# Graph attention layer followed by a top-2 mixture-of-experts feed-forward layer

A Trainium2 kernel in raw Bass, and a series of changes to it. Each change is traced through the code, then its result is given.

Each engine runs its own program in one block, and only semaphores order the engines against one another. The first phase walks groups of four graphs through a software pipeline: the vector and scalar engines form layer-norm statistics, gpsimd normalises and prepares the mask, the tensor engine makes projections, scores and transposes in eight PSUM banks, and the scalar engine evacuates banks and takes exponentials. A short serial section then routes the graphs, counted by `route_dve`, `route_pe` and `route_act`, and writes expert offsets that gpsimd and the tensor engine load into registers. The last phase picks two experts per graph, runs both matmuls with a Gelu between them, adds the weighted results and the bias to `xl_res`, normalises, and stores `x_res`. `run_steps` unrolls the ends of a pipeline and loops over its middle two steps at a time.

## The inputs

The reference program's inputs, by name, type and shape:

~~~text
x: float32 [64, 128, 128]
adj: float32 [64, 128, 128]
L0_gnn_Wv: float32 [128, 128]
L0_gnn_bv: float32 [128]
L0_gnn_Wk: float32 [128, 128]
L0_gnn_bk: float32 [128]
L0_gnn_Wq: float32 [128, 128]
L0_gnn_bq: float32 [128]
L0_gnn_Wo: float32 [128, 128]
L0_gnn_bo: float32 [128]
L0_ffn_Wr: float32 [128, 8]
L0_ffn_br: float32 [8]
L0_ffn_W1: float32 [8, 128, 256]
L0_ffn_b1: float32 [8, 256]
L0_ffn_W2: float32 [8, 256, 128]
L0_ffn_b2: float32 [8, 128]
L0_ffn_gamma: float32 [128]
L0_ffn_beta: float32 [128]
~~~

## The kernel

This version passes the check below.

~~~python
from contextlib import ExitStack
import concourse.bass as bass
from concourse import mybir
F32 = mybir.dt.float32
I32 = mybir.dt.int32
U32 = mybir.dt.uint32
ALU = mybir.AluOpType
ACT = mybir.ActivationFunctionType
AX = mybir.AxisListType
P = 128
G = 4
TOP = 2
NEG = 9000000000000000.0
LN_EPS = 1e-5
RSQRT_MAGIC = float(0x5F3759DF)
NEWTONS = 3
CHAIN1 = 4
CHAIN2 = 4 + 3 * NEWTONS
CAPACITY_FACTOR = 1.25
def wait(engine, semaphore, value):
    if not isinstance(value, int) or value > 0:
        engine.wait_ge(semaphore, value)
def after(engine, semaphore, i, value=1):
    if not isinstance(i, int):
        engine.wait_ge(semaphore, value)
def run_steps(engine, body, first, loop_from, loop_to, end):
    for s in range(first, loop_from):
        body(0, s)
    with engine.Fori(loop_from // 2, loop_to // 2) as i:
        body(i, 0)
        body(i, 1)
    for s in range(loop_to, end):
        body(0, s)
def build(nc, x, adj, Wv, bv, Wk, bk, Wq, bq, Wo, bo, Wr, br, W1, b1, W2, b2, gamma, beta, out):
    GRAPHS, NODES, D = x.shape
    E, _, FF = W1.shape
    FC = FF // P
    GROUPS = GRAPHS // G
    GD = G * D
    W1C = FF + FC
    CAPACITY = float(-(-GRAPHS * NODES * CAPACITY_FACTOR // E))
    assert NODES == P and D == P and FF % P == 0 and GRAPHS % (2 * G) == 0
    def live(g):
        return not isinstance(g, int) or 0 <= g < GROUPS
    def chained(s):
        return live(s + 2) or live(s - 3)
    def ln_columns(s):
        return 0 if live(s + 2) else G, 2 * G if live(s - 3) else G
    bias2_dram = nc.dram_tensor("bias2_scratch", (GRAPHS, D), F32).ap()
    ctx = ExitStack()
    with ctx:
        def sb(name, shape, dt=F32):
            return ctx.enter_context(nc.sbuf_tensor(name, shape, dt))
        def bank(name):
            return ctx.enter_context(nc.psum_tensor(name, [P, GD], F32))
        def sem(name):
            return ctx.enter_context(nc.semaphore(name))
        x_res = sb("x_res", [P, GRAPHS * D])
        xl_res = sb("xl_res", [P, GRAPHS * D])
        xlT_res = sb("xlT_res", [P, GRAPHS * P])
        b2bc = sb("b2bc", [P, GRAPHS * D])
        w1_sb = sb("w1_sb", [P, E * W1C])
        w1v = w1_sb[:, :].rearrange("p (e c) -> p e c", e=E)
        w2_sb = sb("w2_sb", [P, E * FC * D])
        wq_sb, wk_sb, wv_sb, wo_sb = (sb(n, [P, D]) for n in ("wq_sb", "wk_sb", "wv_sb", "wo_sb"))
        wr_sb = sb("wr_sb", [P, E])
        bo_bc = sb("bo_bc", [P, D])
        gamma_bc = sb("gamma_bc", [P, D])
        beta_bc = sb("beta_bc", [P, D])
        br_bc = sb("br_bc", [GRAPHS, E])
        b2_sb = sb("b2_sb", [E, D])
        NROWS = 3 + E * FC
        bias_rows = sb("bias_rows", [NROWS, P])
        bias_cols = sb("bias_cols", [P, 3])
        ident = sb("ident", [P, P])
        ones = sb("ones", [P, W1C])
        adj_sb = sb("adj_sb", [P, 2, GD])
        xn = sb("xn", [P, 2, GD])
        xnT = sb("xnT", [P, GD])
        qT = sb("qT", [P, GD])
        kT = sb("kT", [P, GD])
        vT = sb("vT", [P, GD])
        vw = sb("vw", [P, 2, GD])
        neg_mask = sb("neg_mask", [P, GD])
        score = sb("score", [P, GD])
        prob = sb("prob", [P, GD])
        probT = sb("probT", [P, GD])
        rel = sb("rel", [P, GD])
        xl = sb("xl", [P, 2, GD])
        neg_max = sb("neg_max", [P, 2, G])
        den = sb("den", [P, 2, G])
        rden = sb("rden", [P, 2, G])
        mean_sum = sb("mean_sum", [P, GRAPHS])
        stats = sb("stats", [P, 2, 2 * G, 6])
        mv = sb("mv", [P, 2, 2 * G, 2])
        neg_mean = sb("neg_mean", [P, 2, 2 * G])
        rstd = sb("rstd", [P, 2, 2 * G])
        var_eps = sb("var_eps", [P, 2 * G])
        halved = sb("halved", [P, 2 * G], I32)
        guess = sb("guess", [P, 2 * G], I32)
        log_var = sb("log_var", [P, 2 * G])
        rough = sb("rough", [P, 2 * G])
        newton_y = sb("newton_y", [P, 2 * G])
        newton_t = sb("newton_t", [P, 2 * G])
        rt = sb("rt", [GRAPHS, 16, E])
        r1 = sb("r1", [GRAPHS, 16])
        top_at = sb("top_at", [GRAPHS, E], U32)
        picked = sb("picked", [GRAPHS, 2 * TOP])
        picked_diag = sb("picked_diag", [GRAPHS, 2 * TOP, GRAPHS])
        w_bc = sb("w_bc", [P, TOP, GRAPHS])
        w1_at = sb("w1_at", [1, GRAPHS * TOP], I32)
        w2_at = sb("w2_at", [1, GRAPHS * TOP], I32)
        iota_e = sb("iota_e", [GRAPHS, E])
        denseT = sb("denseT", [E, GRAPHS])
        bias2 = sb("bias2", [GRAPHS, D])
        w1_pick = sb("w1_pick", [P, G, TOP, W1C])
        hT = sb("hT", [P, G, TOP * FC * P])
        neg_mr = sb("neg_mr", [P, G])
        b_p, b_t, b_s, b_y, b_q, b_k, b_v, b_w = (bank("bank_" + n) for n in "ptsyqkvw")
        h_banks, y_banks = (b_q, b_k, b_p, b_y), (b_v, b_w, b_s, b_t)
        x_in = [sem(f"x_in{n}") for n in range(2)]
        adj_in = [sem(f"adj_in{n}") for n in range(2)]
        qkv_w_in, wo_in, rows_in, late_w_in, w1_in, w2_in = (
            sem(n) for n in ("qkv_w_in", "wo_in", "rows_in", "late_w_in", "w1_in", "w2_in"))
        zeroed, ident_ready, const_ready = sem("zeroed"), sem("ident_ready"), sem("const_ready")
        cols_in_psum, cols_ready = sem("cols_in_psum"), sem("cols_ready")
        stats1_done, stats2_done = sem("stats1_done"), sem("stats2_done")
        centred = [sem("xn_centred"), sem("xl_centred")]
        ln_chain, log_ready, guess_ready, ln_ready = (
            sem("ln_chain"), sem("log_ready"), sem("guess_ready"), sem("ln_ready"))
        xn_ready, xnT_in_psum, xnT_ready = sem("xn_ready"), sem("xnT_in_psum"), sem("xnT_ready")
        q_in_psum, k_in_psum, v_in_psum = sem("q_in_psum"), sem("k_in_psum"), sem("v_in_psum")
        q_ready, k_ready, v_ready = sem("q_ready"), sem("k_ready"), sem("v_ready")
        vw_in_psum, vw_ready = sem("vw_in_psum"), sem("vw_ready")
        scores_in_psum, scores_masked = sem("scores_in_psum"), sem("scores_masked")
        neg_mask_ready, score_ready, max_ready = (
            sem("neg_mask_ready"), sem("score_ready"), sem("max_ready"))
        prob_ready, probT_in_psum, probT_ready = (
            sem("prob_ready"), sem("probT_in_psum"), sem("probT_ready"))
        rden_ready, y_in_psum, rel_ready, x1_ready = (
            sem("rden_ready"), sem("y_in_psum"), sem("rel_ready"), sem("x1_ready"))
        xl_ready, xlT_in_psum, xlT_ready, mean_done = (
            sem("xl_ready"), sem("xlT_in_psum"), sem("xlT_ready"), sem("mean_done"))
        xl_saved = [sem(f"xl_saved{n}") for n in range(2)]
        route_pe, route_dve, route_act = sem("route_pe"), sem("route_dve"), sem("route_act")
        experts_ready = sem("experts_ready")
        bias2_ready, bias2_out = sem("bias2_ready"), sem("bias2_out")
        bias2_in = [sem(f"bias2_in{n}") for n in range(2)]
        w1_picked, h_in_psum, gelu_done, e_in_psum = (
            sem("w1_picked"), sem("h_in_psum"), sem("gelu_done"), sem("e_in_psum"))
        res_ready = sem("group_res_ready")
        z0_done, z_done, zstats_done = sem("z0_done"), sem("z_done"), sem("zstats_done")
        ln2_chain, ln2_ready, unit_ready = (
            sem("ln2_chain"), sem("group_ln2_ready"), sem("group_unit_ready"))
        scaled, shifted, final_ready, out_done = (
            sem("group_scaled"), sem("group_shifted"), sem("group_final_ready"), sem("out_done"))
        def group(tensor, g):
            return tensor[:, bass.ds(g * GD, GD)]
        def graph(tensor, b):
            return tensor[:, bass.ds(b * D, D)]
        def places(engine, table, first, graphs, stride):
            at = table[0:1, bass.ds(first * TOP, graphs * TOP)]
            _, values = nc.values_load_multi_w_load_instructions(
                at, engines=[engine], min_val=0, max_val=(E - 1) * stride,
                skip_runtime_bounds_check_because="top-2 of E experts")
            return values
        def by_graph(ap):
            return ap.rearrange("p (g n) -> p g n", g=G)
        def repeat(ap, times):
            return ap.unsqueeze(1).broadcast_to([ap.shape[0], times, ap.shape[1]])
        block = ctx.enter_context(nc.Block())
        @block.sync
        def _(sp):
            x_v = x.rearrange("b n d -> n b d")
            adj_v = adj.rearrange("b n m -> n b m")
            def load_x(i):
                for n in range(2):
                    wait(sp, x_in[n], 16 * i)
                    after(sp, x_in[n], i, 16)
                    sp.dma_start(by_graph(group(x_res, 2 * i + n)),
                                 x_v[:, bass.ds((2 * i + n) * G, G), :]).then_inc(x_in[n], 16)
            def load_adj(i):
                for n in range(2):
                    g = 2 * i + n
                    wait(sp, adj_in[n], 16 * i)
                    wait(sp, neg_mask_ready, g - 1)
                    wait(sp, scores_masked, g - 1)
                    after(sp, adj_in[n], i, 16)
                    sp.dma_start(by_graph(adj_sb[:, n, :]),
                                 adj_v[:, bass.ds(g * G, G), :]).then_inc(adj_in[n], 16)
            load_x(0)
            load_adj(0)
            load_x(1)
            sp.dma_start(wo_sb[:, :], Wo).then_inc(wo_in, 16)
            sp.dma_start(bo_bc[:, :], bo.unsqueeze(0).broadcast_to([P, D])).then_inc(wo_in, 16)
            load_x(2)
            load_adj(1)
            sp.dma_start(wr_sb[:, :], Wr).then_inc(late_w_in, 16)
            sp.dma_start(br_bc[:, :], br.unsqueeze(0).broadcast_to([GRAPHS, E])).then_inc(late_w_in, 16)
            sp.dma_start(b2_sb[:, :], b2).then_inc(late_w_in, 16)
            for dst, src in ((gamma_bc, gamma), (beta_bc, beta)):
                sp.dma_start(dst[:, :], src.unsqueeze(0).broadcast_to([P, D])).then_inc(late_w_in, 16)
            with sp.Fori(2, GROUPS // 2 - 1) as i:
                load_x(i + 1)
                load_adj(i)
            load_adj(GROUPS // 2 - 1)
            sp.dma_start(w1v[:, :, 0:FF], W1.rearrange("e d f -> d e f")).then_inc(w1_in, 16)
            sp.dma_start(w2_sb[:, :].rearrange("p (e c d) -> p e c d", e=E, c=FC),
                         W2.rearrange("e (c p) d -> p e c d", p=P)).then_inc(w2_in, 16)
            sp.wait_ge(bias2_ready, 1)
            sp.dma_start(bias2_dram, bias2[:, :]).then_inc(bias2_out, 16)
            sp.wait_ge(bias2_out, 16)
            bias2_v = bias2_dram.rearrange("(g b) d -> g (b d)", b=G)
            def load_bias2(i):
                for n in range(2):
                    wait(sp, bias2_in[n], 16 * i)
                    after(sp, bias2_in[n], i, 16)
                    sp.dma_start(group(b2bc, 2 * i + n), bias2_v[bass.ds(2 * i + n, 1), :]
                                 .broadcast_to([P, GD])).then_inc(bias2_in[n], 16)
            load_bias2(0)
            with sp.Fori(1, GROUPS // 2) as i:
                load_bias2(i)
            out_v = out.rearrange("b n d -> n b d")
            def store(g):
                sp.wait_ge(final_ready, g + 1)
                after(sp, final_ready, g)
                sp.dma_start(out_v[:, bass.ds(g * G, G), :],
                             by_graph(group(x_res, g))).then_inc(out_done, 16)
            with sp.Fori(0, GROUPS) as g:
                store(g)
            sp.wait_ge(out_done, 16 * GROUPS)
        @block.gpsimd
        def _(pool):
            nc.gpsimd.memset(ident[:, :], 0.0).then_inc(zeroed, 1)
            nc.gpsimd.memset(ones[:, :], 1.0).then_inc(const_ready, 1)
            nc.gpsimd.iota(iota_e[:, :], pattern=[[1, E]], base=0, channel_multiplier=0,
                           allow_small_or_imprecise_dtypes=True).then_inc(const_ready, 1)
            pool.wait_ge(zeroed, 1)
            nc.gpsimd.affine_select(out=ident[:, :], in_=ident[:, :], compare_op=ALU.not_equal,
                                    fill=1.0, base=0, pattern=[[-1, P]],
                                    channel_multiplier=1).then_inc(ident_ready, 1)
            for dst, src in ((wq_sb, Wq), (wk_sb, Wk), (wv_sb, Wv)):
                pool.dma_start(dst[:, :], src).then_inc(qkv_w_in, 16)
            def normalise(dst, g, par, ln, ready):
                def each(ap):
                    return ap[:, par, ln * G:(ln + 1) * G].unsqueeze(2).broadcast_to([P, G, D])
                nc.gpsimd.tensor_tensor(by_graph(dst), by_graph(group(x_res, g)), each(neg_mean),
                                        ALU.add).then_inc(centred[ln], 1)
                wait(pool, centred[ln], g + 1)
                nc.gpsimd.tensor_tensor(by_graph(dst), by_graph(dst), each(rstd),
                                        ALU.mult).then_inc(ready, 1)
            def step(i, c):
                s = 2 * i + c
                g = s + 1
                if live(g):
                    wait(pool, ln_ready, g + 1)
                    wait(pool, xnT_in_psum, g - 1)
                    normalise(xn[:, (c + 1) % 2, :], g, (c + 1) % 2, 0, xn_ready)
                g = s - 1
                if live(g):
                    wait(pool, scores_masked, g + 1)
                    wait(pool, neg_mask_ready, g + 1)
                    nc.gpsimd.tensor_tensor(score[:, :], score[:, :], neg_mask[:, :],
                                            ALU.add).then_inc(score_ready, 1)
                if live(s):
                    pool.wait_ge(adj_in[c % 2], 16 * (i + c // 2 + 1))
                    wait(pool, score_ready, s)
                g = s - 3
                if live(g):
                    wait(pool, ln_ready, g + 6)
                    wait(pool, xlT_in_psum, g - 1)
                    wait(pool, xl_saved[(c + 1) % 2], 16 * (i + (c - 3) // 2))
                    normalise(xl[:, (c + 1) % 2, :], g, c % 2, 1, xl_ready)
                g = s
                if live(g):
                    nc.gpsimd.tensor_scalar(neg_mask[:, :], adj_sb[:, c % 2, :], -1.0, NEG,
                                            ALU.add, ALU.mult).then_inc(neg_mask_ready, 1)
            run_steps(pool, step, -1, 6, 14, GROUPS + 3)
            pool.wait_ge(experts_ready, 1)
            pool.wait_ge(w1_in, 16)
            pool.wait_ge(cols_ready, 2)
            def pick(g, j, at):
                b = g * G + j
                wait(pool, gelu_done, b - G + 1)
                for k in range(TOP):
                    last = nc.gpsimd.tensor_tensor(w1_pick[:, j, k, :],
                                                   w1_sb[:, bass.ds(at[j * TOP + k], W1C)],
                                                   ones[:, :], ALU.mult)
                last.then_inc(w1_picked, 1)
            def residual(i, c):
                g = 2 * i + c
                pool.wait_ge(bias2_in[c], 16 * (i + 1))
                after(pool, bias2_in[c], i, 16)
                nc.gpsimd.tensor_tensor(group(xl_res, g), group(xl_res, g), group(b2bc, g),
                                        ALU.add).then_inc(res_ready, 1)
            def group_step(i, c):
                at = places(mybir.EngineType.Pool, w1_at, (2 * i + c) * G, G, W1C)
                for j in range(G):
                    pick(2 * i + c, j, at)
                if isinstance(i, int) and i == c == 0:
                    for n in range(2):
                        pool.wait_ge(xl_saved[n], 16 * (GROUPS // 2))
                residual(i, c)
            run_steps(pool, group_step, 0, 2, GROUPS, GROUPS)
        @block.scalar
        def _(act):
            nc.scalar.preload_act_table_set("natural_log_exp_and_others")
            for n, src in enumerate((bq, bk, bv)):
                act.dma_start(bias_rows[n:n + 1, :], src.unsqueeze(0)).then_inc(rows_in, 16)
            act.dma_start(bias_rows[3:NROWS, :],
                          b1.rearrange("e (c p) -> (e c) p", p=P)).then_inc(rows_in, 16)
            def relu_of(dst, src, n, ready):
                nc.scalar.activation(dst[:, :], src[:, :], ACT.Relu,
                                     bias=bias_cols[:, n:n + 1]).then_inc(ready, 1)
            def step(i, c):
                s = 2 * i + c
                g = s
                if live(g):
                    act.wait_ge(xnT_in_psum, g + 1)
                    wait(act, v_in_psum, g)
                    nc.scalar.activation(xnT[:, :], b_t[:, :], ACT.Copy).then_inc(xnT_ready, 1)
                g = s - 2
                if live(g):
                    act.wait_ge(probT_in_psum, g + 1)
                    wait(act, y_in_psum, g)
                    nc.scalar.activation(probT[:, :], b_p[:, :], ACT.Copy).then_inc(probT_ready, 1)
                if chained(s):
                    lo, hi = ln_columns(s)
                    act.wait_ge(ln_chain, CHAIN1 * (s + 2) + 2)
                    wait(act, ln_ready, s + 2)
                    nc.scalar.activation(log_var[:, lo:hi], var_eps[:, lo:hi],
                                         ACT.Ln).then_inc(log_ready, 1)
                    act.wait_ge(log_ready, s + 3)
                    nc.scalar.activation(rough[:, lo:hi], log_var[:, lo:hi], ACT.Exp,
                                         scale=-0.5).then_inc(guess_ready, 1)
                g = s - 4
                if live(g):
                    act.wait_ge(xlT_in_psum, g + 1)
                    nc.scalar.activation(group(xlT_res, g), b_t[:, :],
                                         ACT.Copy).then_inc(xlT_ready, 1)
                    act.wait_ge(xl_ready, g + 1)
                    act.dma_start(group(xl_res, g),
                                  xl[:, c % 2, :]).then_inc(xl_saved[c % 2], 16)
                g = s
                if live(g):
                    act.wait_ge(q_in_psum, g + 1)
                    if isinstance(g, int) and g == 0:
                        act.wait_ge(cols_ready, 1)
                    wait(act, scores_in_psum, g)
                    relu_of(qT, b_q, 0, q_ready)
                g = s - 2
                if live(g):
                    act.wait_ge(y_in_psum, g + 1)
                    act.wait_ge(rden_ready, g + 1)
                    wait(act, x1_ready, g)
                    for j in range(G):
                        last = nc.scalar.activation(rel[:, j * D:(j + 1) * D],
                                                    b_y[:, j * D:(j + 1) * D], ACT.Relu,
                                                    scale=rden[:, c % 2, j:j + 1])
                    last.then_inc(rel_ready, 1)
                g = s
                if live(g):
                    act.wait_ge(k_in_psum, g + 1)
                    relu_of(kT, b_k, 1, k_ready)
                    act.wait_ge(v_in_psum, g + 1)
                    wait(act, vw_in_psum, g)
                    relu_of(vT, b_v, 2, v_ready)
                g = s - 1
                if live(g):
                    act.wait_ge(max_ready, g + 1)
                    wait(act, probT_in_psum, g)
                    wait(act, rden_ready, g - 1)
                    for j in range(G):
                        last = nc.scalar.activation(
                            prob[:, j * P:(j + 1) * P], score[:, j * P:(j + 1) * P], ACT.Exp,
                            bias=neg_max[:, (c + 1) % 2, j:j + 1],
                            accum_out=den[:, (c + 1) % 2, j:j + 1])
                    last.then_inc(prob_ready, 1)
            run_steps(act, step, -2, 6, 12, GROUPS + 4)
            act.wait_ge(route_dve, 2)
            nc.scalar.activation(rt[:, 1, :], rt[:, 0, :], ACT.Exp, bias=r1[:, 0:1],
                                 accum_out=r1[:, 1:2]).then_inc(route_act, 1)
            act.wait_ge(route_dve, 9)
            nc.scalar.activation(rt[:, 5, :], rt[:, 4, :], ACT.Exp, bias=r1[:, 3:4],
                                 accum_out=r1[:, 4:5]).then_inc(route_act, 1)
            act.wait_ge(route_dve, 14)
            nc.scalar.activation(r1[:, 7:8], r1[:, 6:7], ACT.Exp).then_inc(route_act, 1)
            nc.scalar.preload_act_table(ACT.Gelu)
            def gelu(g, j):
                b = g * G + j
                act.wait_ge(h_in_psum, b + 1)
                wait(act, e_in_psum, b - G + 1)
                for k in range(TOP):
                    for f in range(FC):
                        at = (k * FC + f) * P
                        last = nc.scalar.activation(
                            hT[:, j, at:at + P], h_banks[j][:, at:at + P], ACT.Gelu,
                            bias=w1_pick[:, j, k, FF + f:FF + f + 1])
                last.then_inc(gelu_done, 1)
            def unit(g, j):
                if j == 0:
                    wait(act, ln2_ready, g + 1)
                last = nc.scalar.activation(graph(xl_res, g * G + j), graph(xl_res, g * G + j),
                                            ACT.Identity, scale=rstd[:, 0, j:j + 1],
                                            bias=neg_mr[:, j:j + 1])
                if j == G - 1:
                    last.then_inc(unit_ready, 1)
            def group_step(g, gelus, units):
                for j in range(G):
                    if gelus:
                        gelu(g, j)
                    if units and j >= 2:
                        unit(g - 2, 2 * j - 4)
                        unit(g - 2, 2 * j - 3)
            group_step(0, True, False)
            group_step(1, True, False)
            with act.Fori(2, GROUPS) as g:
                group_step(g, True, True)
            group_step(GROUPS, False, True)
            group_step(GROUPS + 1, False, True)
        @block.vector
        def _(dve):
            def rsqrt_op(n, chain, base, lo, hi, dst, ready):
                v, t, y = var_eps[:, lo:hi], newton_t[:, lo:hi], newton_y[:, lo:hi]
                dve.wait_ge(chain, base + n + 1)
                if n == 0:
                    op = nc.vector.tensor_scalar(halved[:, lo:hi], v.bitcast(I32), 1, None,
                                                 ALU.logical_shift_right)
                elif n == 1:
                    op = nc.vector.tensor_scalar(guess[:, lo:hi], halved[:, lo:hi], -1.0,
                                                 RSQRT_MAGIC, ALU.mult, ALU.add)
                else:
                    r, m = divmod(n - 2, 3)
                    prev = guess[:, lo:hi].bitcast(F32) if r == 0 else y
                    if m == 0:
                        op = nc.vector.tensor_tensor(t, prev, prev, ALU.mult)
                    elif m == 1:
                        op = nc.vector.scalar_tensor_tensor(t, t, -0.5, v, ALU.mult, ALU.mult)
                    else:
                        to = dst if r == NEWTONS - 1 else y
                        op = nc.vector.scalar_tensor_tensor(to, t, 1.5, prev, ALU.add, ALU.mult)
                op.then_inc(ready if n == 1 + 3 * NEWTONS else chain, 1)
            RSQRT_OPS = 2 + 3 * NEWTONS
            def bias_columns():
                dve.wait_ge(cols_in_psum, 1)
                nc.vector.tensor_copy(bias_cols[:, :], b_t[:, 0:3]).then_inc(cols_ready, 1)
                nc.vector.tensor_copy(w1v[:, :, FF:W1C],
                                      b_t[:, 3:NROWS].rearrange("p (e c) -> p e c", e=E)
                                      ).then_inc(cols_ready, 1)
            def step(i, c):
                s = 2 * i + c
                par, odd = c % 2, (c + 1) % 2
                def x_stats(js):
                    g = s + 3
                    if live(g):
                        for j in js:
                            op = nc.vector.bn_stats(stats[:, odd, j, :], graph(x_res, g * G + j))
                            if j == G - 1:
                                op.then_inc(stats1_done, 1)
                lo, hi = ln_columns(s)
                def refine(n):
                    if not chained(s):
                        return
                    y, t, v = rough[:, lo:hi], newton_t[:, lo:hi], var_eps[:, lo:hi]
                    if n == 0:
                        dve.wait_ge(guess_ready, s + 3)
                        nc.vector.tensor_tensor(t, y, y, ALU.mult).then_inc(ln_chain, 1)
                    elif n == 1:
                        dve.wait_ge(ln_chain, CHAIN1 * (s + 2) + 3)
                        nc.vector.scalar_tensor_tensor(t, t, -0.5, v, ALU.mult,
                                                       ALU.mult).then_inc(ln_chain, 1)
                    else:
                        dve.wait_ge(ln_chain, CHAIN1 * (s + 2) + 4)
                        nc.vector.scalar_tensor_tensor(rstd[:, par, lo:hi], t, 1.5, y, ALU.add,
                                                       ALU.mult).then_inc(ln_ready, 1)
                if live(s + 2):
                    dve.wait_ge(stats1_done, s + 3)
                    wait(dve, xn_ready, s + 1)
                if live(s - 3):
                    dve.wait_ge(stats2_done, s - 2)
                if chained(s):
                    wait(dve, xl_ready, s - 4)
                if live(s + 3):
                    dve.wait_ge(x_in[odd], 16 * (i + (c + 3) // 2 + 1))
                g = s - 2
                if live(g):
                    wait(dve, rel_ready, g - 1)
                    dve.wait_ge(prob_ready, g + 1)
                    nc.vector.reciprocal(rden[:, par, :], den[:, par, :]).then_inc(rden_ready, 1)
                if chained(s):
                    for j in range(lo, hi):
                        op = nc.vector.bn_aggr(mv[:, par, j, :], stats[:, par, j, :])
                    op.then_inc(ln_chain, 1)
                x_stats((0,))
                if chained(s):
                    dve.wait_ge(ln_chain, CHAIN1 * (s + 2) + 1)
                    nc.vector.tensor_scalar(var_eps[:, lo:hi], mv[:, par, lo:hi, 1], LN_EPS, None,
                                            ALU.add).then_inc(ln_chain, 1)
                    nc.vector.tensor_scalar(neg_mean[:, par, lo:hi], mv[:, par, lo:hi, 0], -1.0,
                                            None, ALU.mult)
                if isinstance(s, int) and s == -1:
                    bias_columns()
                g = s - 1
                if live(g):
                    wait(dve, y_in_psum, g - 1)
                    if isinstance(g, int) and g == 0:
                        dve.wait_ge(wo_in, 16 * 2)
                    dve.wait_ge(vw_in_psum, g + 1)
                    nc.vector.tensor_tensor(by_graph(vw[:, odd, :]), by_graph(b_w[:, :]),
                                            repeat(bo_bc[:, :], G), ALU.add).then_inc(vw_ready, 1)
                x_stats((1,))
                if live(g):
                    dve.wait_ge(adj_in[odd], 16 * (i + (c - 1) // 2 + 1))
                    wait(dve, prob_ready, g)
                    dve.wait_ge(scores_in_psum, g + 1)
                    nc.vector.tensor_tensor(score[:, :], b_s[:, :], adj_sb[:, odd, :],
                                            ALU.mult).then_inc(scores_masked, 1)
                x_stats((2,))
                refine(0)
                x_stats((3,))
                refine(1)
                refine(2)
                if live(g):
                    wait(dve, prob_ready, g - 1)
                    dve.wait_ge(score_ready, g + 1)
                    nc.vector.tensor_reduce(neg_max[:, odd, :], by_graph(score[:, :]), AX.X,
                                            ALU.max, negate=True).then_inc(max_ready, 1)
                g = s - 2
                if live(g):
                    dve.wait_ge(rel_ready, g + 1)
                    nc.vector.tensor_tensor(group(x_res, g), group(x_res, g), rel[:, :],
                                            ALU.add).then_inc(x1_ready, 1)
                    dve.wait_ge(x1_ready, g + 1)
                g = s - 5
                if live(g):
                    dve.wait_ge(xlT_ready, g + 1)
                    nc.vector.tensor_reduce(mean_sum[:, bass.ds(g * G, G)],
                                            by_graph(group(xlT_res, g)),
                                            AX.X, ALU.add).then_inc(mean_done, 1)
                g = s - 2
                if live(g):
                    for j in range(G):
                        op = nc.vector.bn_stats(stats[:, odd, G + j, :], graph(x_res, g * G + j))
                    op.then_inc(stats2_done, 1)
            run_steps(dve, step, -3, 6, 12, GROUPS + 5)
            count = [0]
            def then(op):
                count[0] += 1
                op.then_inc(route_dve, 1)
                dve.wait_ge(route_dve, count[0])
            def columns(n):
                return r1[:, n:n + 1]
            vec = nc.vector
            dve.wait_ge(route_pe, 1)
            dve.wait_ge(late_w_in, 16 * 5)
            then(vec.scalar_tensor_tensor(rt[:, 0, :], b_s[0:GRAPHS, 0:E], 1.0 / NODES,
                                          br_bc[:, :], ALU.mult, ALU.add))
            then(vec.tensor_reduce(columns(0), rt[:, 0, :], AX.X, ALU.max, negate=True))
            dve.wait_ge(route_act, 1)
            then(vec.reciprocal(columns(2), columns(1)))
            then(vec.tensor_scalar(rt[:, 2, :], rt[:, 1, :], columns(2), None, ALU.mult))
            dve.wait_ge(route_pe, 2)
            then(vec.tensor_scalar(rt[:, 3, :], b_s[0:GRAPHS, E:2 * E], float(NODES), None, ALU.mult))
            then(vec.reciprocal(rt[:, 6, :], rt[:, 3, :]))
            then(vec.tensor_scalar(rt[:, 7, :], rt[:, 6, :], CAPACITY, 1.0, ALU.mult, ALU.min))
            then(vec.tensor_tensor(rt[:, 4, :], rt[:, 2, :], rt[:, 7, :], ALU.mult))
            then(vec.tensor_reduce(columns(3), rt[:, 4, :], AX.X, ALU.max, negate=True))
            dve.wait_ge(route_act, 2)
            then(vec.reciprocal(columns(5), columns(4)))
            then(vec.tensor_scalar(rt[:, 8, :], rt[:, 5, :], columns(5), None, ALU.mult))
            then(vec.max(rt[:, 9, :], rt[:, 8, :]))
            then(vec.max_index(top_at[:, :], rt[:, 9, :], rt[:, 8, :]))
            then(vec.tensor_tensor(columns(6), rt[:, 9, 1:2], rt[:, 9, 0:1], ALU.subtract))
            then(vec.tensor_copy(picked[:, TOP:2 * TOP], top_at[:, 0:TOP]))
            dve.wait_ge(route_act, 3)
            then(vec.tensor_scalar(columns(8), columns(7), 1.0, None, ALU.add))
            then(vec.reciprocal(picked[:, 0:1], columns(8)))
            then(vec.tensor_tensor(picked[:, 1:2], picked[:, 0:1], columns(7), ALU.mult))
            dve.wait_ge(const_ready, 2)
            dve.wait_ge(ident_ready, 1)
            then(vec.tensor_tensor(picked_diag[:, :, :], repeat(ident[0:GRAPHS, 0:GRAPHS], 2 * TOP),
                                   picked[:, :].unsqueeze(2).broadcast_to([GRAPHS, 2 * TOP, GRAPHS]),
                                   ALU.mult))
            for k in range(TOP):
                then(vec.tensor_scalar(rt[:, 10 + k, :], iota_e[:, :], picked[:, TOP + k:TOP + k + 1],
                                       picked[:, k:k + 1], ALU.is_equal, ALU.mult))
            then(vec.tensor_tensor(rt[:, 12, :], rt[:, 10, :], rt[:, 11, :], ALU.add))
            dve.wait_ge(route_pe, 3)
            for table, stride in ((w1_at, W1C), (w2_at, FC * D)):
                vec.tensor_scalar(table[:, :].rearrange("p (b k) -> p b k", k=TOP),
                                  b_t[0:1, TOP * GRAPHS:2 * TOP * GRAPHS]
                                  .rearrange("p (k b) -> p b k", k=TOP), float(stride), None,
                                  ALU.mult).then_inc(experts_ready, 1)
            vec.tensor_copy(w_bc[:, :, :], b_t[:, 0:TOP * GRAPHS]
                            .rearrange("p (k b) -> p k b", k=TOP)).then_inc(experts_ready, 1)
            dve.wait_ge(route_pe, 4)
            vec.tensor_copy(denseT[:, :], b_s[0:E, 0:GRAPHS]).then_inc(route_dve, 1)
            dve.wait_ge(route_pe, 5)
            vec.tensor_copy(bias2[:, :], b_y[0:GRAPHS, 0:D]).then_inc(bias2_ready, 1)
            dve.wait_ge(experts_ready, 3)
            def z_of(g, j, k):
                b = g * G + j
                by = y_banks[j]
                at = k * D
                if k == 0:
                    dve.wait_ge(e_in_psum, b + 1)
                    if j == 0:
                        dve.wait_ge(res_ready, g + 1)
                else:
                    dve.wait_ge(z0_done, b + 1)
                vec.scalar_tensor_tensor(graph(xl_res, b), by[:, at:at + D],
                                         w_bc[:, k, bass.ds(b, 1)], graph(xl_res, b),
                                         ALU.mult, ALU.add).then_inc((z0_done, z_done)[k], 1)
            def z_stats(b, j):
                vec.bn_stats(stats[:, 0, j, :], graph(xl_res, b)).then_inc(zstats_done, 1)
            def aggregate(g):
                for j in range(G):
                    op = vec.bn_aggr(mv[:, 0, j, :], stats[:, 0, j, :])
                op.then_inc(ln2_chain, 1)
            def chain_op(g, n):
                base = CHAIN2 * g
                if n < 0:
                    dve.wait_ge(ln2_chain, base + 1)
                    vec.tensor_scalar(var_eps[:, 0:G], mv[:, 0, 0:G, 1], LN_EPS, None,
                                      ALU.add).then_inc(ln2_chain, 1)
                elif n < RSQRT_OPS:
                    if n == RSQRT_OPS - 1:
                        wait(dve, unit_ready, g)
                    rsqrt_op(n, ln2_chain, base + 1, 0, G, rstd[:, 0, 0:G], ln2_chain)
                else:
                    dve.wait_ge(ln2_chain, base + RSQRT_OPS + 2)
                    vec.scalar_tensor_tensor(neg_mr[:, :], mv[:, 0, 0:G, 0], -1.0, rstd[:, 0, 0:G],
                                             ALU.mult, ALU.mult).then_inc(ln2_ready, 1)
            def final(g, part):
                u, x1 = by_graph(group(xl_res, g)), by_graph(group(x_res, g))
                if part == 0:
                    dve.wait_ge(unit_ready, g + 1)
                    vec.tensor_tensor(u, u, repeat(gamma_bc[:, :], G), ALU.mult).then_inc(scaled, 1)
                elif part == 1:
                    vec.tensor_tensor(x1, x1, repeat(beta_bc[:, :], G), ALU.add).then_inc(shifted, 1)
                else:
                    dve.wait_ge(scaled, g + 1)
                    dve.wait_ge(shifted, g + 1)
                    vec.tensor_tensor(x1, x1, u, ALU.add).then_inc(final_ready, 1)
            def group_step(g, zs, chain, finals):
                if chain:
                    dve.wait_ge(zstats_done, g * G)
                n = -1
                for j in range(G):
                    if zs:
                        z_of(g, j, 0)
                    if chain and j == 0:
                        aggregate(g - 1)
                    if zs and j > 0:
                        dve.wait_ge(z_done, g * G + j)
                    if chain:
                        chain_op(g - 1, n)
                    if zs and j > 0:
                        z_stats(g * G + j - 1, j - 1)
                    if chain:
                        chain_op(g - 1, n + 1)
                    if zs:
                        z_of(g, j, 1)
                    if chain and n + 2 < RSQRT_OPS + 1:
                        chain_op(g - 1, n + 2)
                    n += 3
                    if finals and j in (1, 2):
                        final(g - 3, j - 1)
                if chain:
                    for n in range(n, RSQRT_OPS + 1):
                        chain_op(g - 1, n)
                if zs:
                    dve.wait_ge(z_done, g * G + G)
                if finals:
                    final(g - 3, 2)
                if zs:
                    z_stats(g * G + G - 1, G - 1)
            group_step(0, True, False, False)
            group_step(1, True, True, False)
            group_step(2, True, True, False)
            with dve.Fori(3, GROUPS) as g:
                group_step(g, True, True, True)
            group_step(GROUPS, False, True, True)
            group_step(GROUPS + 1, False, False, True)
            group_step(GROUPS + 2, False, False, True)
        @block.tensor
        def _(pe):
            pe.wait_ge(ident_ready, 1)
            pe.wait_ge(rows_in, 16 * 4)
            nc.tensor.transpose(b_t[:, 0:NROWS], bias_rows[:, :],
                                ident[0:NROWS, 0:NROWS]).then_inc(cols_in_psum, 1)
            pe.wait_ge(cols_ready, 2)
            pe.wait_ge(qkv_w_in, 16 * 3)
            def transposes(dst, src, done):
                for j in range(G):
                    op = nc.tensor.transpose(dst[:, j * P:(j + 1) * P], src[:, j * P:(j + 1) * P],
                                             ident[:, :])
                op.then_inc(done, 1)
            def products(dst, left, right, done):
                for j in range(G):
                    cut = slice(j * P, (j + 1) * P)
                    op = nc.tensor.matmul(dst[:, cut], left[:, cut],
                                          right[:, cut] if right.shape[-1] == GD else right,
                                          start=True, stop=True)
                op.then_inc(done, 1)
            def step(i, c):
                s = 2 * i + c
                g = s
                if live(g):
                    pe.wait_ge(xn_ready, g + 1)
                    wait(pe, xlT_ready, g - 4)
                    transposes(b_t, xn[:, c % 2, :], xnT_in_psum)
                g = s - 1
                if live(g):
                    pe.wait_ge(q_ready, g + 1)
                    pe.wait_ge(k_ready, g + 1)
                    wait(pe, scores_masked, g)
                    products(b_s, qT, kT, scores_in_psum)
                    if isinstance(g, int) and g == 0:
                        pe.wait_ge(wo_in, 16 * 2)
                    pe.wait_ge(v_ready, g + 1)
                    wait(pe, vw_ready, g)
                    products(b_w, vT, wo_sb[:, :], vw_in_psum)
                g = s - 2
                if live(g):
                    pe.wait_ge(prob_ready, g + 1)
                    wait(pe, probT_ready, g)
                    transposes(b_p, prob, probT_in_psum)
                g = s - 4
                if live(g):
                    pe.wait_ge(xl_ready, g + 1)
                    if live(s):
                        wait(pe, xnT_ready, s + 1)
                    else:
                        wait(pe, xlT_ready, g)
                    transposes(b_t, xl[:, c % 2, :], xlT_in_psum)
                def project(w, dst, done, free):
                    if live(s):
                        pe.wait_ge(xnT_ready, s + 1)
                        wait(pe, free, s)
                        nc.tensor.matmul(dst[:, :], w[:, :], xnT[:, :], start=True,
                                         stop=True).then_inc(done, 1)
                project(wq_sb, b_q, q_in_psum, q_ready)
                g = s - 2
                if live(g):
                    pe.wait_ge(probT_ready, g + 1)
                    pe.wait_ge(vw_ready, g + 1)
                    wait(pe, rel_ready, g)
                    products(b_y, probT, vw[:, c % 2, :], y_in_psum)
                project(wk_sb, b_k, k_in_psum, k_ready)
                project(wv_sb, b_v, v_in_psum, v_ready)
            run_steps(pe, step, 0, 6, 16, GROUPS + 4)
            pe.wait_ge(mean_done, GROUPS)
            pe.wait_ge(late_w_in, 16 * 5)
            pe.wait_ge(const_ready, 2)
            nc.tensor.matmul(b_s[0:GRAPHS, 0:E], mean_sum[:, :], wr_sb[:, :], start=True,
                             stop=True).then_inc(route_pe, 1)
            pe.wait_ge(route_dve, 4)
            nc.tensor.matmul(b_s[0:GRAPHS, E:2 * E], ones[0:GRAPHS, 0:GRAPHS], rt[:, 2, :],
                             start=True, stop=True).then_inc(route_pe, 1)
            pe.wait_ge(route_dve, 19)
            nc.tensor.matmul(b_t[:, 0:2 * TOP * GRAPHS], ones[0:GRAPHS, 0:P],
                             picked_diag[:, :, :].rearrange("b q c -> b (q c)"), start=True,
                             stop=True).then_inc(route_pe, 1)
            pe.wait_ge(route_dve, 22)
            nc.tensor.transpose(b_s[0:E, 0:GRAPHS], rt[:, 12, :],
                                ident[0:GRAPHS, 0:GRAPHS]).then_inc(route_pe, 1)
            pe.wait_ge(route_dve, 23)
            nc.tensor.matmul(b_y[0:GRAPHS, 0:D], denseT[:, :], b2_sb[:, :], start=True,
                             stop=True).then_inc(route_pe, 1)
            pe.wait_ge(w2_in, 16)
            pe.wait_ge(experts_ready, 3)
            pe.wait_ge(bias2_ready, 1)
            pe.wait_ge(xlT_ready, GROUPS)
            def hidden(g, j):
                b = g * G + j
                pe.wait_ge(w1_picked, b + 1)
                wait(pe, gelu_done, b - G + 1)
                for k in range(TOP):
                    for f in range(FC):
                        at = (k * FC + f) * P
                        op = nc.tensor.matmul(h_banks[j][:, at:at + P],
                                              w1_pick[:, j, k, f * P:(f + 1) * P],
                                              graph(xlT_res, b), start=True, stop=True)
                op.then_inc(h_in_psum, 1)
            def experts(b, j, at):
                pe.wait_ge(gelu_done, b + 1)
                wait(pe, z_done, b - G + 1)
                for k in range(TOP):
                    for f in range(FC):
                        op = nc.tensor.matmul(y_banks[j][:, k * D:(k + 1) * D],
                                              hT[:, j, (k * FC + f) * P:(k * FC + f + 1) * P],
                                              w2_sb[:, bass.ds(at[k] + f * D, D)],
                                              start=(f == 0), stop=(f == FC - 1))
                op.then_inc(e_in_psum, 1)
            LAG = 2
            def group_step(g, lagging):
                first = 0 if lagging else LAG
                at = places(mybir.EngineType.PE, w2_at, g * G + first - LAG, G - first, FC * D)
                for j in range(G):
                    hidden(g, j)
                    if j >= first:
                        n = TOP * (j - first)
                        experts(g * G + j - LAG, (j - LAG) % G, at[n:n + TOP])
            group_step(0, False)
            group_step(1, True)
            with pe.Fori(2, GROUPS) as g:
                group_step(g, True)
            at = places(mybir.EngineType.PE, w2_at, GRAPHS - LAG, LAG, FC * D)
            for n in range(LAG):
                experts(GRAPHS - LAG + n, G - LAG + n, at[n * TOP:(n + 1) * TOP])
_INS = ["x", "adj", "L0_gnn_Wv", "L0_gnn_bv", "L0_gnn_Wk", "L0_gnn_bk", "L0_gnn_Wq", "L0_gnn_bq",
        "L0_gnn_Wo", "L0_gnn_bo", "L0_ffn_Wr", "L0_ffn_br", "L0_ffn_W1", "L0_ffn_b1", "L0_ffn_W2",
        "L0_ffn_b2", "L0_ffn_gamma", "L0_ffn_beta"]
def kernel(**inputs):
    import numpy as np
    import concourse.bacc as bacc
    from concourse.bass_utils import run_bass_kernel_spmd
    nc = bacc.Bacc("TRN2", target_bir_lowering=False, num_devices=1)
    arrays, args = {}, []
    for name in _INS:
        a = np.ascontiguousarray(inputs[name])
        arrays["in_" + name] = a
        args.append(nc.dram_tensor("in_" + name, a.shape, mybir.dt.from_np(a.dtype),
                                   kind="ExternalInput").ap())
    result = nc.dram_tensor("out_0", inputs["x"].shape, F32, kind="ExternalOutput").ap()
    build(nc, *args, result)
    r = run_bass_kernel_spmd(nc, [arrays], core_ids=[0])
    return r.results[0]["out_0"]
~~~

## The check

Each version is built for the chip and then run in the instruction-level simulator with its race detector on. The run must end, and the outputs must be finite and agree with the reference within bounds. A version can fail by a data race (a PSUM bank conflict among them), a semaphore race, a deadlock, NaN or inf, wrong values, a read of memory that it has not written, or a refusal by the build. The simulator fills memory that was never written with NaN and refuses most reads of bytes that still belong to an earlier tile.

## Change 1, to the kernel above

~~~diff
--- before.py
+++ after.py
@@ -380,11 +380,12 @@
             act.wait_ge(route_dve, 2)
             nc.scalar.activation(rt[:, 1, :], rt[:, 0, :], ACT.Exp, bias=r1[:, 0:1],
                                  accum_out=r1[:, 1:2]).then_inc(route_act, 1)
-            act.wait_ge(route_dve, 9)
+            act.wait_ge(route_dve, 8)
             nc.scalar.activation(rt[:, 5, :], rt[:, 4, :], ACT.Exp, bias=r1[:, 3:4],
                                  accum_out=r1[:, 4:5]).then_inc(route_act, 1)
-            act.wait_ge(route_dve, 14)
-            nc.scalar.activation(r1[:, 7:8], r1[:, 6:7], ACT.Exp).then_inc(route_act, 1)
+            act.wait_ge(route_dve, 12)
+            nc.scalar.activation(r1[:, 7:8], r1[:, 6:7], ACT.Exp,
+                                 scale=r1[:, 5:6]).then_inc(route_act, 1)
             nc.scalar.preload_act_table(ACT.Gelu)
             def gelu(g, j):
                 b = g * G + j
@@ -397,13 +398,13 @@
                             hT[:, j, at:at + P], h_banks[j][:, at:at + P], ACT.Gelu,
                             bias=w1_pick[:, j, k, FF + f:FF + f + 1])
                 last.then_inc(gelu_done, 1)
-            def unit(g, j):
+            def unit(g, j, end=G - 1):
                 if j == 0:
                     wait(act, ln2_ready, g + 1)
                 last = nc.scalar.activation(graph(xl_res, g * G + j), graph(xl_res, g * G + j),
                                             ACT.Identity, scale=rstd[:, 0, j:j + 1],
                                             bias=neg_mr[:, j:j + 1])
-                if j == G - 1:
+                if j == end:
                     last.then_inc(unit_ready, 1)
             def group_step(g, gelus, units):
                 for j in range(G):
~~~

On the scalar engine this lowers two `route_dve` thresholds, from 9 to 8 and 14 to 12, scales the third routing Exp by `r1[:, 5:6]`, and gives `unit` an `end` parameter. Two things are to be checked: whether `rt[:, 4, :]` and `r1[:, 3:4]` are both written when `route_dve` reaches 8, and whether at 12 `r1[:, 6:7]` is written and holds a difference needing that scale.

On the vector engine each `then` adds one to `route_dve` and waits for it, so the counts are fixed. Step 8 is `then(vec.tensor_tensor(rt[:, 4, :], rt[:, 2, :], rt[:, 7, :], ALU.mult))`, and step 9 is the `tensor_reduce` into `columns(3)`, which is `r1[:, 3:4]`. The second Exp reads `rt[:, 4, :]` as input and `r1[:, 3:4]` as `bias`. At 8 the input is written, but the same count releases step 9, so the write of that column and the read of it run with nothing between them.

Step 12 is `vec.max` into `rt[:, 9, :]`, while `columns(6)` is written at step 14, from values that step 11 has already multiplied by `columns(5)`. The third Exp would read the column two steps early and scale a normalised difference again.

That second fault is met later, because step 10 stands behind `dve.wait_ge(route_act, 2)`, which only the second Exp supplies. Callers pass `unit` two arguments, so `end` stays `G - 1`. The race is on `r1[:, 3:4]`.

Verdict: it fails with a data race.

Result: the version failed with a data race.

~~~text
RaceCondition: Single-core race (core 0)
READ(r1) without proper synchronization with prior op WRITE(r1) which is DVE instruction #468, but this READ is only synchronized with DVE instructions through #467.
Prior Instruction I-2292 : DVE TensorReduce wait:S[route_dve]>=8 out=[dt.float32@r1_set+3:[[16, 64], [1, 1]]] in=[dt.float32@rt_set+32:[[128, 64], [1, 8]]] op=AluOpType.max axis=AxisListType.X negate=True  update:S[route_dve]++1
Current Instruction I-1295 : ACT Activation wait:S[route_dve]>=8 out=[dt.float32@rt_set+40:[[128, 64], [1, 8]], dt.float32@r1_set+4:[[16, 64], [1, 1]]] in=[dt.float32@rt_set+32:[[128, 64], [1, 8]], dt.float32@r1_set+3:[[16, 64], [1, 1]], 1, 0] func=ActivationFunctionType.Exp  update:S[route_act]++1
~~~

## Change 2, to the kernel above

~~~diff
--- before.py
+++ after.py
@@ -758,19 +758,21 @@
             pe.wait_ge(route_dve, 4)
             nc.tensor.matmul(b_s[0:GRAPHS, E:2 * E], ones[0:GRAPHS, 0:GRAPHS], rt[:, 2, :],
                              start=True, stop=True).then_inc(route_pe, 1)
-            pe.wait_ge(route_dve, 19)
-            nc.tensor.matmul(b_t[:, 0:2 * TOP * GRAPHS], ones[0:GRAPHS, 0:P],
-                             picked_diag[:, :, :].rearrange("b q c -> b (q c)"), start=True,
-                             stop=True).then_inc(route_pe, 1)
-            pe.wait_ge(route_dve, 22)
+            def spread(dst, lo, step):
+                pe.wait_ge(route_dve, step)
+                nc.tensor.matmul(dst[:, 0:TOP * GRAPHS], ones[0:GRAPHS, 0:P],
+                                 picked_diag[:, lo:lo + TOP, :].rearrange("b q c -> b (q c)"),
+                                 start=True, stop=True).then_inc(route_pe, 1)
+            spread(b_w, TOP, 14)
+            spread(b_t, 0, 18)
+            pe.wait_ge(route_dve, 21)
             nc.tensor.transpose(b_s[0:E, 0:GRAPHS], rt[:, 12, :],
                                 ident[0:GRAPHS, 0:GRAPHS]).then_inc(route_pe, 1)
-            pe.wait_ge(route_dve, 23)
+            pe.wait_ge(route_dve, 22)
             nc.tensor.matmul(b_y[0:GRAPHS, 0:D], denseT[:, :], b2_sb[:, :], start=True,
                              stop=True).then_inc(route_pe, 1)
             pe.wait_ge(w2_in, 16)
-            pe.wait_ge(experts_ready, 3)
-            pe.wait_ge(bias2_ready, 1)
+            pe.wait_ge(experts_ready, 2)
             pe.wait_ge(xlT_ready, GROUPS)
             def hidden(g, j):
                 b = g * G + j
@@ -798,6 +800,9 @@
                 first = 0 if lagging else LAG
                 at = places(mybir.EngineType.PE, w2_at, g * G + first - LAG, G - first, FC * D)
                 for j in range(G):
+                    if not lagging and j == G - 1:
+                        pe.wait_ge(experts_ready, 3)
+                        pe.wait_ge(bias2_ready, 1)
                     hidden(g, j)
                     if j >= first:
                         n = TOP * (j - first)
~~~

This splits the tensor engine's `picked_diag` matmul into two `spread` calls, into `b_w` and `b_t`, with new `route_dve` thresholds, and defers two waits into the first `group_step`. Two things are to be checked: whether each slice of `picked_diag` is written at `route_dve` 14 and 18, and whether the vector engine's `route_pe` waits and reads match the banks and columns the matmuls now write.

`picked_diag` has one writer, the nineteenth `then` on the vector engine. Step 14 writes `columns(6)` and step 18 writes `picked[:, 1:2]`. `spread(b_w, TOP, 14)` reads `picked_diag[:, lo:lo + TOP, :]` with `lo` 2 once the count is 14. The tensor engine already stands at that wait, because step 5 needed `route_pe` 2 from its previous matmul. The vector engine still has step 15, `dve.wait_ge(route_act, 3)` and steps 16 to 18 before step 19, so the matmul streams bytes that nothing has written. `spread(b_t, 0, 18)` is one step short as well.

The vector engine still takes the expert indices after `dve.wait_ge(route_pe, 3)` from `b_t[0:1, TOP * GRAPHS:2 * TOP * GRAPHS]`. Count 3 now comes from the matmul into `b_w`, and the matmul into `b_t` writes only columns `0:TOP * GRAPHS`. The waits for 4 and 5 likewise fall one matmul early.

Those mismatches come after step 22, so the unwritten read of `picked_diag` is met first.

Verdict: it reads memory that it has not written, or goes out of bounds.

Result: the version read memory that it had not written, or went out of bounds.

~~~text
RuntimeError: Attempt to read data for sbuf tensor picked_diag (id: 58) accessed memory that's uninitialized
~~~

## Change 3, to the kernel above

~~~diff
--- before.py
+++ after.py
@@ -120,8 +120,8 @@
         h_banks, y_banks = (b_q, b_k, b_p, b_y), (b_v, b_w, b_s, b_t)
         x_in = [sem(f"x_in{n}") for n in range(2)]
         adj_in = [sem(f"adj_in{n}") for n in range(2)]
-        qkv_w_in, wo_in, rows_in, late_w_in, w1_in, w2_in = (
-            sem(n) for n in ("qkv_w_in", "wo_in", "rows_in", "late_w_in", "w1_in", "w2_in"))
+        gnn_w_in, rows_in, late_w_in, w1_in, w2_in = (
+            sem(n) for n in ("gnn_w_in", "rows_in", "late_w_in", "w1_in", "w2_in"))
         zeroed, ident_ready, const_ready = sem("zeroed"), sem("ident_ready"), sem("const_ready")
         cols_in_psum, cols_ready = sem("cols_in_psum"), sem("cols_ready")
         stats1_done, stats2_done = sem("stats1_done"), sem("stats2_done")
@@ -191,15 +191,8 @@
             load_x(0)
             load_adj(0)
             load_x(1)
-            sp.dma_start(wo_sb[:, :], Wo).then_inc(wo_in, 16)
-            sp.dma_start(bo_bc[:, :], bo.unsqueeze(0).broadcast_to([P, D])).then_inc(wo_in, 16)
             load_x(2)
             load_adj(1)
-            sp.dma_start(wr_sb[:, :], Wr).then_inc(late_w_in, 16)
-            sp.dma_start(br_bc[:, :], br.unsqueeze(0).broadcast_to([GRAPHS, E])).then_inc(late_w_in, 16)
-            sp.dma_start(b2_sb[:, :], b2).then_inc(late_w_in, 16)
-            for dst, src in ((gamma_bc, gamma), (beta_bc, beta)):
-                sp.dma_start(dst[:, :], src.unsqueeze(0).broadcast_to([P, D])).then_inc(late_w_in, 16)
             with sp.Fori(2, GROUPS // 2 - 1) as i:
                 load_x(i + 1)
                 load_adj(i)
@@ -239,8 +232,6 @@
             nc.gpsimd.affine_select(out=ident[:, :], in_=ident[:, :], compare_op=ALU.not_equal,
                                     fill=1.0, base=0, pattern=[[-1, P]],
                                     channel_multiplier=1).then_inc(ident_ready, 1)
-            for dst, src in ((wq_sb, Wq), (wk_sb, Wk), (wv_sb, Wv)):
-                pool.dma_start(dst[:, :], src).then_inc(qkv_w_in, 16)
             def normalise(dst, g, par, ln, ready):
                 def each(ap):
                     return ap[:, par, ln * G:(ln + 1) * G].unsqueeze(2).broadcast_to([P, G, D])
@@ -309,6 +300,15 @@
                 act.dma_start(bias_rows[n:n + 1, :], src.unsqueeze(0)).then_inc(rows_in, 16)
             act.dma_start(bias_rows[3:NROWS, :],
                           b1.rearrange("e (c p) -> (e c) p", p=P)).then_inc(rows_in, 16)
+            for dst, src in ((wq_sb, Wq), (wk_sb, Wk), (wv_sb, Wv), (wo_sb, Wo)):
+                act.dma_start(dst[:, :], src).then_inc(gnn_w_in, 16)
+            act.dma_start(bo_bc[:, :], bo.unsqueeze(0).broadcast_to([P, D])).then_inc(gnn_w_in, 16)
+            act.dma_start(wr_sb[:, :], Wr).then_inc(late_w_in, 16)
+            act.dma_start(br_bc[:, :], br.unsqueeze(0).broadcast_to([GRAPHS, E])).then_inc(late_w_in, 16)
+            act.dma_start(b2_sb[:, :], b2).then_inc(late_w_in, 16)
+            for dst, src in ((gamma_bc, gamma), (beta_bc, beta)):
+                act.dma_start(dst[:, :], src.unsqueeze(0).broadcast_to([P, D])).then_inc(late_w_in, 16)
+            act.wait_ge(cols_ready, 1)
             def relu_of(dst, src, n, ready):
                 nc.scalar.activation(dst[:, :], src[:, :], ACT.Relu,
                                      bias=bias_cols[:, n:n + 1]).then_inc(ready, 1)
@@ -344,8 +344,6 @@
                 g = s
                 if live(g):
                     act.wait_ge(q_in_psum, g + 1)
-                    if isinstance(g, int) and g == 0:
-                        act.wait_ge(cols_ready, 1)
                     wait(act, scores_in_psum, g)
                     relu_of(qT, b_q, 0, q_ready)
                 g = s - 2
@@ -498,13 +496,11 @@
                                             ALU.add).then_inc(ln_chain, 1)
                     nc.vector.tensor_scalar(neg_mean[:, par, lo:hi], mv[:, par, lo:hi, 0], -1.0,
                                             None, ALU.mult)
-                if isinstance(s, int) and s == -1:
-                    bias_columns()
                 g = s - 1
                 if live(g):
                     wait(dve, y_in_psum, g - 1)
                     if isinstance(g, int) and g == 0:
-                        dve.wait_ge(wo_in, 16 * 2)
+                        dve.wait_ge(gnn_w_in, 16 * 5)
                     dve.wait_ge(vw_in_psum, g + 1)
                     nc.vector.tensor_tensor(by_graph(vw[:, odd, :]), by_graph(b_w[:, :]),
                                             repeat(bo_bc[:, :], G), ALU.add).then_inc(vw_ready, 1)
@@ -542,7 +538,9 @@
                     for j in range(G):
                         op = nc.vector.bn_stats(stats[:, odd, G + j, :], graph(x_res, g * G + j))
                     op.then_inc(stats2_done, 1)
-            run_steps(dve, step, -3, 6, 12, GROUPS + 5)
+            step(0, -3)
+            bias_columns()
+            run_steps(dve, step, -2, 6, 12, GROUPS + 5)
             count = [0]
             def then(op):
                 count[0] += 1
@@ -690,7 +688,7 @@
             nc.tensor.transpose(b_t[:, 0:NROWS], bias_rows[:, :],
                                 ident[0:NROWS, 0:NROWS]).then_inc(cols_in_psum, 1)
             pe.wait_ge(cols_ready, 2)
-            pe.wait_ge(qkv_w_in, 16 * 3)
+            pe.wait_ge(gnn_w_in, 16 * 5)
             def transposes(dst, src, done):
                 for j in range(G):
                     op = nc.tensor.transpose(dst[:, j * P:(j + 1) * P], src[:, j * P:(j + 1) * P],
@@ -716,8 +714,6 @@
                     pe.wait_ge(k_ready, g + 1)
                     wait(pe, scores_masked, g)
                     products(b_s, qT, kT, scores_in_psum)
-                    if isinstance(g, int) and g == 0:
-                        pe.wait_ge(wo_in, 16 * 2)
                     pe.wait_ge(v_ready, g + 1)
                     wait(pe, vw_ready, g)
                     products(b_w, vT, wo_sb[:, :], vw_in_psum)
~~~

This moves the attention and late weight loads to the scalar queue, merges `qkv_w_in` and `wo_in` into `gnn_w_in`, and runs `bias_columns` right after the vector engine's first step. Two things are to be checked: whether the scalar engine's early `cols_ready` wait is reachable without work queued behind it, and whether every reader of the moved loads waits for the full count of `gnn_w_in` or `late_w_in`.

The scalar engine issues the four `rows_in` DMAs before `act.wait_ge(cols_ready, 1)`. The tensor engine needs only `ident_ready` from gpsimd and `rows_in` 64 to transpose the rows into `b_t`. On the vector engine `step(0, -3)` has one live part, the statistics of group 0, behind `x_in[0]` at 16, which the first sync load supplies. `bias_columns` then waits for `cols_in_psum` and raises `cols_ready` to 2. No link of this chain needs scalar compute, so the wait is met, and it covers every later `relu_of`. The tensor engine's wait for 2 keeps its next write of `b_t` behind both copies.

`gnn_w_in` counts five DMAs, 80 in all. The tensor engine waits for 80 before its first step, which covers the four matrices, and the vector engine waits for 80 before the first use of `bo_bc`. `late_w_in` also totals 80, and both engines wait for 80 before routing. The Trainium skill, "DMA: Bandwidth & Descriptors", says only a full count proves landing, and each wait asks for the whole total.

Verdict: it passes the check.

Result: the version passed the check.

## Change 4, on top of change 3

~~~diff
--- before.py
+++ after.py
@@ -20,9 +20,9 @@
 def wait(engine, semaphore, value):
     if not isinstance(value, int) or value > 0:
         engine.wait_ge(semaphore, value)
-def after(engine, semaphore, i, value=1):
+def after(engine, semaphore, i):
     if not isinstance(i, int):
-        engine.wait_ge(semaphore, value)
+        engine.wait_ge(semaphore, 1)
 def run_steps(engine, body, first, loop_from, loop_to, end):
     for s in range(first, loop_from):
         body(0, s)
@@ -144,8 +144,7 @@
         xl_saved = [sem(f"xl_saved{n}") for n in range(2)]
         route_pe, route_dve, route_act = sem("route_pe"), sem("route_dve"), sem("route_act")
         experts_ready = sem("experts_ready")
-        bias2_ready, bias2_out = sem("bias2_ready"), sem("bias2_out")
-        bias2_in = [sem(f"bias2_in{n}") for n in range(2)]
+        bias2_ready, bias2_out, bias2_in = sem("bias2_ready"), sem("bias2_out"), sem("bias2_in")
         w1_picked, h_in_psum, gelu_done, e_in_psum = (
             sem("w1_picked"), sem("h_in_psum"), sem("gelu_done"), sem("e_in_psum"))
         res_ready = sem("group_res_ready")
@@ -176,7 +175,7 @@
             def load_x(i):
                 for n in range(2):
                     wait(sp, x_in[n], 16 * i)
-                    after(sp, x_in[n], i, 16)
+                    after(sp, x_in[n], i)
                     sp.dma_start(by_graph(group(x_res, 2 * i + n)),
                                  x_v[:, bass.ds((2 * i + n) * G, G), :]).then_inc(x_in[n], 16)
             def load_adj(i):
@@ -185,7 +184,7 @@
                     wait(sp, adj_in[n], 16 * i)
                     wait(sp, neg_mask_ready, g - 1)
                     wait(sp, scores_masked, g - 1)
-                    after(sp, adj_in[n], i, 16)
+                    after(sp, adj_in[n], i)
                     sp.dma_start(by_graph(adj_sb[:, n, :]),
                                  adj_v[:, bass.ds(g * G, G), :]).then_inc(adj_in[n], 16)
             load_x(0)
@@ -203,16 +202,11 @@
             sp.wait_ge(bias2_ready, 1)
             sp.dma_start(bias2_dram, bias2[:, :]).then_inc(bias2_out, 16)
             sp.wait_ge(bias2_out, 16)
-            bias2_v = bias2_dram.rearrange("(g b) d -> g (b d)", b=G)
-            def load_bias2(i):
-                for n in range(2):
-                    wait(sp, bias2_in[n], 16 * i)
-                    after(sp, bias2_in[n], i, 16)
-                    sp.dma_start(group(b2bc, 2 * i + n), bias2_v[bass.ds(2 * i + n, 1), :]
-                                 .broadcast_to([P, GD])).then_inc(bias2_in[n], 16)
-            load_bias2(0)
-            with sp.Fori(1, GROUPS // 2) as i:
-                load_bias2(i)
+            sp.dma_start(b2bc[:, 0:GD], bias2_dram[0:G, :].rearrange("b d -> (b d)").unsqueeze(0)
+                         .broadcast_to([P, GD])).then_inc(bias2_in, 16)
+            sp.wait_ge(bias2_in, 16)
+            sp.dma_start(b2bc[:, GD:], bias2_dram[G:, :].rearrange("b d -> (b d)").unsqueeze(0)
+                         .broadcast_to([P, (GROUPS - 1) * GD])).then_inc(bias2_in, 16)
             out_v = out.rearrange("b n d -> n b d")
             def store(g):
                 sp.wait_ge(final_ready, g + 1)
@@ -278,21 +272,25 @@
                                                    w1_sb[:, bass.ds(at[j * TOP + k], W1C)],
                                                    ones[:, :], ALU.mult)
                 last.then_inc(w1_picked, 1)
-            def residual(i, c):
-                g = 2 * i + c
-                pool.wait_ge(bias2_in[c], 16 * (i + 1))
-                after(pool, bias2_in[c], i, 16)
+            def residual(g, b2_count):
+                pool.wait_ge(bias2_in, b2_count)
                 nc.gpsimd.tensor_tensor(group(xl_res, g), group(xl_res, g), group(b2bc, g),
                                         ALU.add).then_inc(res_ready, 1)
-            def group_step(i, c):
-                at = places(mybir.EngineType.Pool, w1_at, (2 * i + c) * G, G, W1C)
-                for j in range(G):
-                    pick(2 * i + c, j, at)
-                if isinstance(i, int) and i == c == 0:
-                    for n in range(2):
-                        pool.wait_ge(xl_saved[n], 16 * (GROUPS // 2))
-                residual(i, c)
-            run_steps(pool, group_step, 0, 2, GROUPS, GROUPS)
+            at = places(mybir.EngineType.Pool, w1_at, 0, G, W1C)
+            pick(0, 0, at)
+            pick(0, 1, at)
+            for n in range(2):
+                pool.wait_ge(xl_saved[n], 16 * (GROUPS // 2))
+            residual(0, 16)
+            pick(0, 2, at)
+            pick(0, 3, at)
+            with pool.Fori(1, GROUPS) as g:
+                at = places(mybir.EngineType.Pool, w1_at, g * G, G, W1C)
+                pick(g, 0, at)
+                pick(g, 1, at)
+                residual(g, 32)
+                pick(g, 2, at)
+                pick(g, 3, at)
         @block.scalar
         def _(act):
             nc.scalar.preload_act_table_set("natural_log_exp_and_others")
~~~

This fixes the threshold in `after` at 1, loads `b2bc` by two DMAs counted on one `bias2_in`, and places `residual` between the second and third `pick` of each group. Two things are to be checked: whether `load_x` and `load_adj` stay ordered by their `16 * i` waits, and whether `bias2_in` counts of 16 and 32 cover the part of `b2bc` each `residual` reads.

`load_x` runs with 0, 1, 2 and then `i + 1` from 3; `load_adj` runs with 0, 1 and then `i` from 2. Before load `i`, exactly `i` DMAs of 16 have been issued on that semaphore, so the wait for `16 * i` leaves none in flight there. In the loops this is at least 48 and 32, and `store` waits for `g + 1`, so a further wait for 1 asks nothing more. `adj_sb` reuse stays guarded by the two waits for `g - 1`.

The first `b2bc` DMA fills columns `0:GD` and the sync engine waits for 16 before issuing the second, which fills `GD:`. Count 16 therefore proves group 0, read by `residual(0, 16)`, and 32 proves all groups read by `residual(g, 32)`.

The first `residual` also follows both `xl_saved` totals. Holding `pick(0, 2)` behind it closes no circle: `bias2_ready` needs routing matmuls that precede `hidden` in the tensor program. Later residuals follow picks that need only `gelu_done` through graph 1 of the previous group.

Verdict: it passes the check.

Result: the version passed the check.
